# A change to a kernel

A Trainium2 kernel in raw Bass. Each change is traced through the code before it is run; then its result is given, and at the end why.

## The inputs

From the reference program:

~~~python
kernel_name = 'mk_hybrid_d2_jaxref_r8_81f2cd'
~~~

The reference program's inputs, by name, type and shape:

~~~text
L0_attn_a_x: float32 [32, 256, 128]
L0_attn_a_W_dq: float32 [32, 128]
L0_attn_a_W_uq: float32 [128, 32]
L0_attn_a_W_dkv: float32 [32, 128]
L0_attn_a_W_uk: float32 [128, 32]
L0_attn_a_W_uv: float32 [128, 32]
L0_attn_a_W_o: float32 [128, 128]
L0_attn_b_Wq: float32 [128, 128]
L0_attn_b_Wk: float32 [128, 128]
L0_attn_b_Wv: float32 [128, 128]
L0_attn_b_Wo: float32 [128, 128]
L0_ffn_gate_w: float32 [8, 128]
L0_ffn_w1: float32 [8, 128, 128]
L0_ffn_b1: float32 [8, 128]
L0_ffn_w2: float32 [8, 128, 128]
L0_ffn_b2: float32 [8, 128]
L0_ffn_w3: float32 [8, 128, 128]
L0_ffn_b3: float32 [8, 128]
L0_ffn_sw1: float32 [256, 128]
L0_ffn_sw2: float32 [256, 128]
L0_ffn_sw3: float32 [128, 256]
L1_attn_a_Wq: float32 [128, 1024]
L1_attn_a_Wk: float32 [128, 1024]
L1_attn_a_Wv: float32 [128, 1024]
L1_attn_a_Wo: float32 [1024, 128]
L1_attn_a_proj: float32 [64, 64]
L1_attn_b_Wq: float32 [128, 128]
L1_attn_b_Wk: float32 [128, 128]
L1_attn_b_Wv: float32 [128, 128]
L1_attn_b_Wb: float32 [128, 4]
L1_attn_b_conv_q_w: float32 [128, 4]
L1_attn_b_conv_k_w: float32 [128, 4]
L1_attn_b_conv_v_w: float32 [128, 4]
L1_attn_b_local_w: float32 [128, 7]
L1_attn_b_mid_w: float32 [128, 25]
L1_attn_b_r_w1: float32 [184, 368]
L1_attn_b_r_b1: float32 [368]
L1_attn_b_r_w2: float32 [368, 16]
L1_attn_b_r_b2: float32 [16]
L1_attn_b_mix_w: float32 [4, 32]
L1_attn_b_onorm_w: float32 [32]
L1_attn_b_Wo: float32 [128, 128]
L1_ffn_gate_w: float32 [128, 8]
L1_ffn_w1: float32 [8, 128, 512]
L1_ffn_w2: float32 [8, 512, 128]
~~~

## The kernel

This version passes the check below. Parts that the changes do not touch are left out, as marked.

~~~python
from contextlib import ExitStack
import numpy as np
import concourse.bass as bass
from concourse import mybir
F32 = mybir.dt.float32
BF16 = mybir.dt.bfloat16
ALU = mybir.AluOpType
ACT = mybir.ActivationFunctionType
AX = mybir.AxisListType
# ... lines 10 to 16 stand in the diff
    def __init__(self, sem, per, credit):
        self.sem, self.per, self.credit = sem, per, per if credit else 0
    def now(self, i, n=None):
        return i * self.per + (self.per if n is None else n) + self.credit
    def last(self, i, n=None):
        assert self.credit
        return i * self.per + (self.per if n is None else n)
class Stage:
    def __init__(self, nc, name):
        self.nc, self.name, self.ctx = nc, name, ExitStack()
        self.counters = []
    def __enter__(self):
        self.ctx.__enter__()
        return self
    def sb(self, name, shape, dt=F32):
        return self.ctx.enter_context(self.nc.sbuf_tensor(f"{self.name}_{name}", shape, dt))
    def ps(self, name, cols, dt=F32):
        return self.ctx.enter_context(self.nc.psum_tensor(f"{self.name}_{name}", [P, cols], dt))
    def semaphore(self, name, per, credit=False):
        s = Counter(self.ctx.enter_context(self.nc.semaphore(f"{self.name}_{name}")), per, credit)
        self.counters.append(s)
        return s
    def chain(self):
        return self.semaphore("vector_chain", 1)
    def give_credits(self, eng):
        for s in self.counters:
            if s.credit:
                eng.sem_inc(s.sem, s.credit)
# ... lines 45 to 51 left out
class Chain:
    def __init__(self, eng, counter):
        self.eng, self.sem, self.n = eng, counter.sem, 0
    def restart(self):
        self.eng.sem_clear(self.sem)
        self.n = 0
    def mark(self, ins):
        self.n += 1
        ins.then_inc(self.sem, 1)
        return self.n
    def need(self, n):
        self.eng.wait_ge(self.sem, n)
    def link(self, ins):
        self.need(self.mark(ins))
def const_table():
# ... lines 67 to 84 left out
    out, at, n = [], {}, 0
    for k, v in parts.items():
        v = np.asarray(v, np.float32).reshape(P, -1)
        at[k] = (n, n + v.shape[1])
# ... lines 89 to 93 left out
    def c(self, name):
        a, b = CONST_AT[name]
        return self.consts[:, a:b]
def residual(sh, vec, c, i, y, done):
    x = sh.x[:, bass.ds(2 * i, 2), :]
    n = c.mark(vec.tensor_tensor(x, x, y, ALU.add))
    c.need(n)
    for k in range(2):
        ins = vec.bn_stats(sh.stats[:, bass.ds(2 * i + k, 1), :], sh.x[:, bass.ds(2 * i + k, 1), :])
    if done is not None:
        ins.then_inc(done.sem, 1)
def front_vector(sh, st, vec, ch, i, xhat):
    for k in range(2):
        ins = vec.tensor_scalar(xhat[:, k, :], sh.x[:, bass.ds(2 * i + k, 1), :],
                                sh.mean[:, bass.ds(2 * i + k, 1)], sh.rstd[:, bass.ds(2 * i + k, 1)],
                                ALU.subtract, ALU.mult)
    return ins
def finish_stats(sh, name):
    nc = sh.nc
    with Stage(nc, name) as st:
# ... lines 114 to 116 left out
        with nc.Block() as block:
            s, mean, rstd = sh.stats, sh.mean[:, 0:sh.tiles], sh.rstd[:, 0:sh.tiles]
            @block.vector
            def _(vec):
                c = Chain(vec, ch)
                vec.tensor_tensor(mean, s[:, :, 1], s[:, :, 4], ALU.add)
                vec.tensor_tensor(var[:], s[:, :, 2], s[:, :, 5], ALU.add)
                c.link(vec.tensor_tensor(dm[:], s[:, :, 1], s[:, :, 4], ALU.subtract))
                c.link(vec.tensor_tensor(dm[:], dm[:], dm[:], ALU.mult))
                c.link(vec.tensor_scalar(dm[:], dm[:], 0.25, LN_EPS, ALU.mult, ALU.add))
                vec.scalar_tensor_tensor(var[:], var[:], 1.0 / D, dm[:], ALU.mult, ALU.add).then_inc(var_ready.sem, 1)
                c.link(vec.tensor_scalar(mean, mean, 0.5, None, ALU.mult))
                vec.wait_ge(std_ready.sem, 1)
                vec.reciprocal(rstd, var[:])
            @block.scalar
            def _(act):
                act.wait_ge(var_ready.sem, 1)
                act.activation(var[:], var[:], ACT.Sqrt).then_inc(std_ready.sem, 1)
def latent_attention(sh, w):
# ... lines 136 to 188 stand in the diff
                    return pe.matmul(out, lhsT, rhs, start=True, stop=True)
                mm(FR[:, 0:128], w["A_wdq"], w["A_wuqT"])
                mm(FR[:, 128:256], w["A_wuqT"], w["A_wdq"])
                mm(FR[0:L, 256:384], w["A_wuv"], w["A_woT"]).then_inc(prep.sem, 1)
                pe.wait_ge(prep_sb.sem, 1)
                mm(O[0:L, 0:128], w["A_wuk"], wqT[:])
                mm(O[:, 128:256], w["A_wdkv"], veff[:]).then_inc(prep.sem, 1)
# ... lines 196 to 274 stand in the diff
                act.copy(wq[:], FR[:, 0:128])
                act.copy(wqT[:], FR[:, 128:256])
                act.copy(veff[:], FR[0:L, 256:384]).then_inc(prep_sb.sem, 1)
                act.wait_ge(prep.sem, 2)
                act.copy(keffT[:], O[0:L, 0:128])
                act.copy(wv[:], O[:, 128:256]).then_inc(prep_sb.sem, 1)
# ... lines 281 to 377 stand in the diff
        xhat, xT = st.sb("xhat", [P, 2, K, P]), st.sb("xT", [P, 2, K * P])
        XT = [st.ps(f"xT_ps{j}", 512) for j in range(2)]
        LG = [st.ps(f"logits_ps{j}", 512) for j in range(2)]
        xhat_ready = st.semaphore("xhat_ready", 2)
        turned, xT_sb = st.semaphore("turned", 2, True), st.semaphore("xT_sb", 2, True)
        scored, scored_sb = st.semaphore("scored", 2, True), st.semaphore("scored_sb", 2, True)
        kept = st.semaphore("kept", 2, True)
        with nc.Block() as block:
            @block.gpsimd
            def _(pool):
                st.give_credits(pool)
                with pool.Fori(0, turns) as i:
                    for j in range(2):
                        pool.wait_ge(xT_sb.sem, xT_sb.now(i, j + 1))
                        if xT_all is not None:
                            pool.tensor_copy(xT_all[:, bass.ds(i * 1024 + 512 * j, 512)], xT[:, j, :]).then_inc(kept.sem, 1)
                        else:
                            pool.sem_inc(kept.sem, 1)
            @block.vector
            def _(vec):
                with vec.Fori(0, turns) as i:
                    for j in range(2):
                        vec.wait_ge(turned.sem, turned.last(i, j + 1))
                        for k in range(K):
                            t = 2 * K * i + K * j + k
                            ins = vec.tensor_scalar(xhat[:, j, k, :], sh.x[:, bass.ds(t, 1), :], sh.mean[:, bass.ds(t, 1)],
                                                    sh.rstd[:, bass.ds(t, 1)], ALU.subtract, ALU.mult)
                        ins.then_inc(xhat_ready.sem, 1)
            @block.tensor
            def _(pe):
                with pe.Fori(0, turns) as i:
                    for j in range(2):
                        pe.wait_ge(xhat_ready.sem, xhat_ready.now(i, j + 1))
                        pe.wait_ge(xT_sb.sem, xT_sb.last(i, j + 1))
                        for k in range(K):
                            ins = pe.transpose(XT[j][:, 128 * k:128 * k + 128], xhat[:, j, k, :], sh.c("ident"))
                        ins.then_inc(turned.sem, 1)
                    for j in range(2):
                        pe.wait_ge(xT_sb.sem, xT_sb.now(i, j + 1))
                        pe.wait_ge(scored_sb.sem, scored_sb.last(i, j + 1))
                        for k in range(K):
                            ins = pe.matmul(LG[j][:, 8 * k:8 * k + 8], xT[:, j, 128 * k:128 * k + 128], gate_w, start=True, stop=True)
                        ins.then_inc(scored.sem, 1)
            @block.scalar
            def _(act):
                with act.Fori(0, turns) as i:
                    for j in range(2):
                        act.wait_ge(turned.sem, turned.now(i, j + 1))
                        act.wait_ge(scored.sem, scored.last(i, j + 1))
                        act.wait_ge(kept.sem, kept.last(i, j + 1))
# ... lines 428 to 431 left out
def softmax8(sh, name, logits, after=None):
    nc, n = sh.nc, sh.tiles
    with Stage(nc, name) as st:
        ch, shifted, expd = st.chain(), st.semaphore("shifted", 1), st.semaphore("expd", 1)
# ... lines 436 to 451 left out
            def _(act):
                act.wait_ge(shifted.sem, 1)
                act.activation(logits[:], logits[:], ACT.Exp).then_inc(expd.sem, 1)
def top2_ffn(sh, w, name):
    nc, NE, NS = sh.nc, 8, sh.seqs
    with ExitStack() as ctx:
# ... lines 458 to 483 left out
        with Stage(nc, name) as st:
            g, picked = st.sb("g", [P, 4, NE]), st.sb("picked", [P, 4, NE], BF16)
            identb, touch = st.sb("identb", [P, P], BF16), st.sb("touch", [P, 1])
# ... lines 487 to 489 left out
            GB, MB, Y = (st.ps(n, 512) for n in ("g_ps", "picked_ps", "y_ps"))
            H = [st.ps("h0_ps", 512), st.ps("h1_ps", 512)]
            X = [st.ps("x0_ps", 512), st.ps("x1_ps", 512)]
            ch = st.chain()
            ready = st.semaphore("ready", 1)
# ... lines 495 to 503 left out
            out_ps, out_read = st.semaphore("out_ps", 1, True), st.semaphore("out_read", 1, True)
            with nc.Block() as block:
# ... lines 506 to 508 left out
                    pool.tensor_copy(identb[:], sh.c("ident")).then_inc(ready.sem, 1)
# ... lines 510 to 515 left out
                def _(pe):
                    pe.wait_ge(ready.sem, 1)
                    with pe.Fori(0, NS // 2) as i:
# ... lines 519 to 569 left out
                        for k in range(4):
                            t = slice(128 * k, 128 * k + 128)
                            for s in range(2):
                                pe.matmul(Y[:, t], hz[:, s, t], w["B_sw3T"][:, 128 * s:128 * s + 128], start=(k == 0 and s == 0), stop=False,
                                          skip_group_check=True)
# ... lines 575 to 605 left out
                def _(vec):
                    c = Chain(vec, ch)
                    with vec.Fori(0, NS // 2) as i:
# ... lines 609 to 611 left out
                        def scale(e):
# ... lines 613 to 657 left out
def linear_attention_small(sh, w):
    nc, NH, HS, NS = sh.nc, 16, 8, sh.seqs
    EPS = 1e-8
    with Stage(nc, "small") as st:
        xhat, xT = st.sb("xhat", [P, 2, P]), st.sb("xT", [P, T])
        e, f = st.sb("e", [P, 2 * T]), st.sb("f", [P, 2 * T])
        neg = st.sb("neg", [P, 2 * T])
        q_h, k_t = st.sb("q_h", [P, 4, T]), st.sb("k_t", [P, T])
        v_pad, state = st.sb("v_pad", [P, 2, NH * (P + HS)]), st.sb("state", [P, P])
# ... lines 667 to 669 left out
        S = st.ps("scores", 2048)
        FR, QK, O, Y = (st.ps(n, 512) for n in ("front_ps", "qk_ps", "o_ps", "y_ps"))
        ch = st.chain()
        ready, mask_ready = st.semaphore("ready", 1), st.semaphore("mask_ready", 1)
        xhat_ready = st.semaphore("xhat_ready", 1)
        xT_ps, xT_sb = st.semaphore("xT_ps", 1), st.semaphore("xT_sb", 1)
        qk_ps, v_ps, v_sb = st.semaphore("qk_ps", 1), st.semaphore("v_ps", 1), st.semaphore("v_sb", 1)
        neg_ready, elu_in, f_ready, q_ready = (st.semaphore(n, 1) for n in ("neg_ready", "elu_in", "f_ready", "q_ready"))
# ... lines 678 to 680 left out
        scored, masked, summed = st.semaphore("scored", 4), st.semaphore("masked", 4, True), st.semaphore("summed", 4, True)
        y_ready, out_ps, out_read = st.semaphore("y_ready", 1, True), st.semaphore("out_ps", 1), st.semaphore("out_read", 1, True)
        with nc.Block() as block:
            @block.gpsimd
            def _(pool):
                st.give_credits(pool)
                pool.tensor_copy(upto_all[:, 0:P], sh.c("upto_f"))
                pool.memset(upto_all[:, P:T], 1.0).then_inc(mask_ready.sem, 1)
                pool.memset(v_pad[:], 0.0).then_inc(ready.sem, 1)
            @block.tensor
            def _(pe):
                def mm(out, lhsT, rhs, start=True, stop=True, **k):
                    return pe.matmul(out, lhsT, rhs, start=start, stop=stop, **k)
                def turn_x():
                    for k in range(2):
                        ins = pe.transpose(FR[:, 128 * k:128 * k + 128], xhat[:, k, :], sh.c("ident"))
                    ins.then_inc(xT_ps.sem, 1)
                def project_qk():
                    mm(QK[:, 0:T], w["C_wqT"], xT[:])
                    mm(QK[:, T:2 * T], w["C_wkT"], xT[:]).then_inc(qk_ps.sem, 1)
                def project_v():
                    for k in range(2):
                        ins = mm(FR[:, T + 128 * k:T + 128 * k + 128], xT[:, 128 * k:128 * k + 128], w["C_wvT"])
                    ins.then_inc(v_ps.sem, 1)
# ... lines 705 to 710 left out
                with pe.Fori(0, NS) as i:
                    def scores(u):
                        k, jp = u // 2, u % 2
# ... lines 714 to 718 left out
                        for j in (2 * jp, 2 * jp + 1):
                            for r in range(4):
                                c0 = 512 * j + 128 * r
# ... lines 722 to 768 left out
                def take_x():
                    act.copy(xT[:], FR[:, 0:T]).then_inc(xT_sb.sem, 1)
# ... lines 771 to 797 left out
                        ins = vec.tensor_scalar(q_h[:, r, :], f[:, 0:T], sh.c("head_rows")[:, r:r + 1], None, ALU.mult)
# ... lines 799 to 829 left out
def linear_attention_large(sh, w):
    nc, NH, HS, NS = sh.nc, 16, 64, sh.seqs
    NU = NH // 2
    EPS = 1e-6
    V1 = HS + 1
    with Stage(nc, "large") as st:
        wqp, wkp = st.sb("wqp", [P, NH * HS]), st.sb("wkp", [P, NH * HS])
        xhat, xT = st.sb("xhat", [P, 2, P]), st.sb("xT", [P, T])
# ... lines 838 to 840 left out
        den, y, yT = st.sb("den", [P, 2, 4]), st.sb("y", [P, 2, 2, 2, HS]), st.sb("yT", [P, 2, T])
        S = st.ps("scores", 2048)
        QK, O, YT, Y = (st.ps(n, 512) for n in ("qk_ps", "o_ps", "yT_ps", "y_ps"))
        ch = st.chain()
        ready = st.semaphore("ready", 1)
        prep, prep_sb = st.semaphore("prep", 1), st.semaphore("prep_sb", 1)
        xhat_ready = st.semaphore("xhat_ready", 1)
        xT_ps, xT_sb = st.semaphore("xT_ps", 1), st.semaphore("xT_sb", 1)
        v_ps, v_sb = st.semaphore("v_ps", 4), st.semaphore("v_sb", 4, True)
        qk_ps = st.semaphore("qk_ps", NU)
        neg_ready = st.semaphore("neg_ready", NU)
        elu_in, f_ready = st.semaphore("elu_in", NU), st.semaphore("f_ready", NU, True)
        scored, masked, summed = st.semaphore("scored", NU, True), st.semaphore("masked", NU, True), st.semaphore("summed", NU, True)
        y_ready, turned, turned_sb = st.semaphore("y_ready", NU, True), st.semaphore("turned", NU, True), st.semaphore("turned_sb", NU, True)
        projected = st.semaphore("projected", NU, True)
        out_read = st.semaphore("out_read", 1, True)
# ... lines 857 to 863 left out
            def _(pool):
                st.give_credits(pool)
                pool.memset(v1[:, :, :, HS:V1], 1.0)
                pool.memset(mask3[:, 1, :], 1.0)
                pool.tensor_copy(mask3[:, 0, :], sh.c("upto_f"))
                pool.tensor_copy(mask3[:, 2, :], sh.c("upto_f")).then_inc(ready.sem, 1)
# ... lines 870 to 879 left out
                def turn_x():
                    for k in range(2):
                        ins = pe.transpose(QK[:, 128 * k:128 * k + 128], xhat[:, k, :], sh.c("ident"))
                    ins.then_inc(xT_ps.sem, 1)
# ... lines 884 to 963 left out
                def take_x():
                    act.copy(xT[:], QK[:, 0:T]).then_inc(xT_sb.sem, 1)
# ... lines 966 to 979 left out
                    def take_v(n):
                        act.wait_ge(v_ps.sem, v_ps.now(i, n + 1))
                        act.copy(v1[:, n // 2, 8 * (n % 2):8 * (n % 2) + 8, 0:HS], (O, YT)[n % 2][:].rearrange("p (h d) -> p h d", h=8)).then_inc(v_sb.sem, 1)
# ... lines 983 to 1011 left out
                    def mask(p):
                        vec.wait_ge(scored.sem, scored.now(i, p + 1))
                        prev(vec, summed, i, p - 1)
                        vec.tensor_tensor(A[:, p % 2].rearrange("p a (b t) -> p a b t", b=3),
                                          S[:, 1024 * (p % 2):1024 * (p % 2) + 1024].rearrange("p (a b t) -> p a b t", a=2, b=4)[:, :, 0:3, :],
                                          mask3[:].unsqueeze(1).broadcast_to([P, 2, 3, P]), ALU.mult).then_inc(masked.sem, 1)
# ... lines 1018 to 1038 left out
def expert_choice_ffn(sh, w, name):
    nc, NE, NS = sh.nc, 8, sh.seqs
# ... lines 1041 to 1043 left out
    rows = min(16, NS) * NE
    groups = NS * NE // rows
    per_group = rows // NE
    with ExitStack() as ctx:
# ... lines 1048 to 1052 left out
        with Stage(nc, name + "_pick") as st:
# ... lines 1054 to 1056 left out
            PT, ST = st.ps("pT_ps", groups * T), st.ps("slots_ps", 1024)
            pk = st.sb("pk", [P, 2, NS * NE])
            ch, split = st.chain(), st.semaphore("split", 1)
            turned, turned_sb = st.semaphore("turned", 1), st.semaphore("turned_sb", 1)
# ... lines 1061 to 1080 left out
                def _(act):
                    act.wait_ge(turned.sem, 1)
                    act.copy(pT[:].rearrange("p g t -> p (g t)"), PT[0:rows, :]).then_inc(turned_sb.sem, 1)
# ... lines 1084 to 1109 left out
            xhat = st.sb("xhat", [P, 4, P])
# ... lines 1111 to 1124 left out
            turned, turned_sb = st.semaphore("turned", NE, True), st.semaphore("turned_sb", NE, True)
# ... lines 1126 to 1134 left out
                def _(pool):
                    st.give_credits(pool)
# ... lines 1137 to 1156 left out
                        def turn(e):
                            prev(pe, turned_sb, i, e)
                            for k in range(2):
                                ins = pe.transpose(TR[:, P * k:P * k + P], selp[:, k, e].rearrange("p s c -> p (s c)"), sh.c("ident"))
                            ins.then_inc(turned.sem, 1)
# ... lines 1162 to 1264 left out
    nc, NH, HS, NS = sh.nc, 4, 32, sh.seqs
# ... lines 1266 to 1276 left out
        prep, prep_sb, ready = (st.semaphore(n, 1) for n in ("prep", "prep_sb", "ready"))
        class Lane:
            def __init__(self, q):
                def sb(name, shape):
                    return st.sb(f"{name}{q}", shape)
# ... lines 1282 to 1284 left out
                self.xhat, self.xT = sb("xhat", [P, 2, P]), sb("xT", [P, TAPS - 1 + T])
# ... lines 1286 to 1307 left out
                self.oT, self.xR = sb("oT", [P, T]), sb("xR", [P, T])
                self.ps = st.ps(f"banks{q}", 2048)
                self.B = [self.ps[:, 512 * b:512 * b + 512] for b in range(4)]
                self.out_read = sem("out_read", 1, True)
# ... lines 1312 to 1372 left out
                def turn_x(L):
                    for k in range(2):
                        ins = pe.transpose(L.B[2][:, col(k)], L.xhat[:, k, :], ident)
                    ins.then_inc(L.xT_ps.sem, 1)
# ... lines 1377 to 1518 left out
                def take_x(L):
                    act.copy(L.xT[:, TAPS - 1:TAPS - 1 + T], L.B[2][:, 0:T]).then_inc(L.xT_sb.sem, 1)
# ... lines 1521 to 1528 left out
                def take_qk(n):
                    for L in lanes:
                        act.wait_ge(L.qk_turned.sem, n)
                        act.copy(L.qk_t[:].rearrange("p n k d -> p (n k d)"), L.B[2][:]).then_inc(L.qkt_sb.sem, 1)
# ... lines 1533 to 1602 left out
                    ins = vec.tensor_scalar(diag[:, tau, :], sh.c("ident"), w["G_mid"][:, tau:tau + 1], None, ALU.mult)
# ... lines 1604 to 1647 left out
                            vec.tensor_tensor(mats(L.A[:, f]), four[:, :, 0:P], over("before", NH), ALU.mult)
# ... lines 1649 to 1652 left out
                        vec.tensor_tensor(mats(L.Um), mats(L.Um), over("ident", 8), ALU.add).then_inc(L.first_u.sem, 1)
# ... lines 1654 to 1792 left out
    sh = Shared()
    sh.nc, sh.seqs = nc, x_in.shape[0]
    sh.tiles = x_in.shape[0] * T // P
    with ExitStack() as ctx:
        def sb(name, shape, dt=F32):
            return ctx.enter_context(nc.sbuf_tensor(name, shape, dt))
        sh.x = sb("x", [P, sh.tiles + PAD, D])
        sh.stats = sb("stats", [P, sh.tiles, 6])
        sh.mean, sh.rstd = sb("mean", [P, sh.tiles + PAD]), sb("rstd", [P, sh.tiles + PAD])
        sh.consts = sb("consts", list(const_in.shape))
# ... lines 1803 to 1816 left out
                def _(sync):
                    for n in range(parts):
                        sync.dma_start(sh.x[:, n * step:(n + 1) * step, :], xv[:, n * step:(n + 1) * step, :]).then_inc(x_in_sb[n].sem, 16)
                @block.scalar
                def _(act):
                    act.dma_start(sh.consts[:], const_in).then_inc(weights_sb.sem, 16)
                    for k, a in weights_in.items():
                        act.dma_start(w[k][:], a).then_inc(weights_sb.sem, 16)
                    act.wait_ge(weights_sb.sem, 16 * (1 + len(w)))
# ... lines 1826 to 1846 left out
                def _(sync):
                    sync.dma_start(out.rearrange("s (k p) d -> p (s k) d", p=P), sh.x[:, 0:sh.tiles, :]).then_inc(stored.sem, 16)
                    sync.wait_ge(stored.sem, 16)
# ... lines 1850 to 1867 left out
~~~

## The check

Each version is built for the chip and then run in the instruction-level simulator with its race detector on. The run must end, and the outputs must be finite and agree with the reference within bounds. A version can fail by a data race, a semaphore race, a deadlock, NaN or inf, wrong values, a read of memory that it has not written, or a refusal by the build. The simulator fills memory that was never written with NaN and refuses most reads of bytes that still belong to an earlier tile.

## Change 1, to the kernel above

~~~diff
--- before.py
+++ after.py
@@ -10,7 +10,7 @@
 P = 128
 D = 128
 T = 256
-PAD = 4
+PAD = 6
 LN_EPS = 1e-5
 NEG = -1e30
 class Counter:
@@ -136,53 +136,60 @@
     nc, NH, HS, L = sh.nc, 16, 8, 32
     SCALE = float(HS) ** -0.5
     NS = sh.seqs
+    GROUPS, SLOT, VW = 6, 32, 201
     with Stage(nc, "latent") as st:
         wq, wqT, keffT, veff = (st.sb("wq", [P, P]), st.sb("wqT", [P, P]), st.sb("keffT", [L, P]), st.sb("veff", [L, P]))
         wk, wv = st.sb("wk", [P, P]), st.sb("wv", [P, P])
-        identb, negb = st.sb("identb", [P, P], BF16), st.sb("negb", [P, P], BF16)
+        identb, negb = st.sb("identb", [P, P], BF16), st.sb("negb", [P, 4, P], BF16)
+        minus, lane, warm = st.sb("minus", [P, P]), st.sb("lane", [P, 4]), st.sb("warm", [P, 1])
         xhat, xT = st.sb("xhat", [P, 2, P]), st.sb("xT", [P, T])
-        q_h, k_f = st.sb("q_h", [P, 4, T]), st.sb("k_f", [P, T])
-        v_pad = st.sb("v_pad", [P, 2, NH * (P + HS)])
-        probs = st.sb("probs", [P, 2, 1024])
-        probsT = st.sb("probsT", [P, 2, 1024])
-        mx, rs = st.sb("mx", [P, 6, 8]), st.sb("rs", [P, 2, NH])
-        yT, y = st.sb("yT", [P, T]), st.sb("y", [P, 2, NH, HS])
-        S = st.ps("scores", 2048)
-        PT = st.ps("probsT_ps", 1024)
+        q_f = [st.sb(f"q_f{s}", [P, T]) for s in range(2)]
+        k_h = [st.sb(f"k_h{s}", [P, 4, T]) for s in range(2)]
+        q_h = [st.sb(f"q_h{s}", [P, 4, T]) for s in range(2)]
+        k_f = [st.sb(f"k_f{s}", [P, T]) for s in range(2)]
+        k_s = st.sb("k_s", [P, T])
+        v_pad = [st.sb(f"v_pad{s}", [P, 2, 3 * VW]) for s in range(2)]
+        probs = [st.sb(f"probs{u}", [P, NH, P]) for u in range(3)]
+        mx, part = st.sb("mx", [P, 2, P]), st.sb("part", [P, 2, NH])
+        nmB = st.sb("nmB", [P, 2, 4, P])
+        oT, rs, y = st.sb("oT", [P, 2 * T]), st.sb("rs", [P, 2, GROUPS, 3]), st.sb("y", [P, 2, 3, GROUPS, HS])
+        R = st.ps("ring", 3072)
         FR = st.ps("front_ps", 512)
         O = st.ps("out_ps", 512)
         ch = st.chain()
-        prep = st.semaphore("prep", 1)
-        prep_sb = st.semaphore("prep_sb", 1)
-        zeroed = st.semaphore("zeroed", 1)
+        prep, prep_sb = st.semaphore("prep", 1), st.semaphore("prep_sb", 1)
+        laid, zeroed = st.semaphore("laid", 1), st.semaphore("zeroed", 1)
         xhat_ready = st.semaphore("xhat_ready", 1)
-        xT_ps, xT_sb = st.semaphore("xT_ps", 1), st.semaphore("xT_sb", 1)
-        qk_ps, v_ps = st.semaphore("qk_ps", 1), st.semaphore("v_ps", 1)
-        q_ready, k_ready, v_ready = (st.semaphore(n, 1) for n in ("q_ready", "k_ready", "v_ready"))
-        scored = st.semaphore("scored", 6)
-        shifted = st.semaphore("shifted", 6, True)
-        expd = st.semaphore("expd", 6)
-        added = st.semaphore("added", 6, True)
-        turned = st.semaphore("turned", 6, True)
-        turned_sb = st.semaphore("turned_sb", 6, True)
-        summed = st.semaphore("summed", 6, True)
-        yT_sb, y_turned = st.semaphore("yT_sb", 1), st.semaphore("y_turned", 1)
-        out_read = st.semaphore("out_read", 1, True)
-        def unit(u):
-            g, jp = u // 2, u % 2
-            if g == 0:
-                return 0, [(j, r, [(0, j * 512 + r * 128)]) for j in (2 * jp, 2 * jp + 1) for r in range(4)]
-            return 1, [(j, 2 * (g - 1) + r, [(0, j * 512 + r * 256), (1, j * 512 + r * 256 + 128)])
-                       for j in (2 * jp, 2 * jp + 1) for r in range(2)]
-        def by_head(u, ap):
-            g, jp = u // 2, u % 2
-            rows = (0, 4) if g == 0 else (2 * g - 2, 2 * g)
-            return ap.rearrange("p (j r) -> p j r", r=4)[:, 2 * jp:2 * jp + 2, rows[0]:rows[1]]
+        xT_ps, xT_sb, qk_ps, v_ps, v_sb = (st.semaphore(n, 1) for n in ("xT_ps", "xT_sb", "qk_ps", "v_ps", "v_sb"))
+        qk_sb, kh_ready, qh_ready = (st.semaphore(n, 1) for n in ("qk_sb", "kh_ready", "qh_ready"))
+        scored, reduced = st.semaphore("scored", 6), st.semaphore("reduced", 6)
+        mx_ready, mx_turned, lowered = (st.semaphore(n, 1) for n in ("mx_ready", "mx_turned", "lowered"))
+        shifted, expd, masked = st.semaphore("shifted", 6), st.semaphore("expd", 6), st.semaphore("masked", 4)
+        pool_step = st.semaphore("pool_step", 1)
+        summed = st.semaphore("summed", 3)
+        oT_sb, y_turned, out_read = (st.semaphore(n, 1) for n in ("oT_sb", "y_turned", "out_read"))
+        S_SLOT = ((0, 1), (1, 2), (2, 0))
+        T_SLOT = ((2, 0), (0, 1), (1, 2))
+        S_TILES = ((0, 0), (1, 0), (1, 1))
+        T_TILES = ((0, 0), (0, 1), (1, 1))
+        def bank(slot, j):
+            return R[:, 1024 * slot + 512 * (j % 2):1024 * slot + 512 * (j % 2) + 512]
+        def pair(slot):
+            return R[:, 1024 * slot:1024 * slot + 1024].rearrange("p (h t) -> p h t", h=8)
+        def until(eng, counter, n, m=None):
+            count = counter.now(n, m)
+            if not isinstance(count, int) or count > 0:
+                eng.wait_ge(counter.sem, count)
+        def pairs(eng, seq):
+            seq(0, 0)
+            seq(1, 1)
+            if NS > 2:
+                with eng.Fori(1, NS // 2) as i:
+                    for s in range(2):
+                        seq(2 * i + s, s)
+        def started(n):
+            return not isinstance(n, int) or n >= 0
         with nc.Block() as block:
-            @block.gpsimd
-            def _(pool):
-                st.give_credits(pool)
-                pool.memset(v_pad[:], 0.0).then_inc(zeroed.sem, 1)
             @block.tensor
             def _(pe):
                 def mm(out, lhsT, rhs):
@@ -196,79 +203,143 @@
                 pe.wait_ge(prep_sb.sem, 2)
                 mm(O[:, 256:384], w["A_wdkv"], keffT[:]).then_inc(prep.sem, 1)
                 pe.wait_ge(prep_sb.sem, 3)
-                def turn_x():
+                def turn_x(n):
+                    until(pe, xhat_ready, n)
+                    until(pe, v_sb, n - 1)
                     for k in range(2):
                         ins = pe.transpose(FR[:, 128 * k:128 * k + 128], xhat[:, k, :], sh.c("ident"))
                     ins.then_inc(xT_ps.sem, 1)
-                def project_qk():
+                def project_qk(n):
+                    until(pe, xT_sb, n)
                     mm(FR[:, 0:T], wq[:], xT[:])
                     mm(FR[:, T:2 * T], wk[:], xT[:]).then_inc(qk_ps.sem, 1)
-                def project_v():
+                def project_v(n):
+                    until(pe, qk_sb, n)
                     for k in range(2):
                         ins = mm(FR[:, 128 * k:128 * k + 128], xT[:, 128 * k:128 * k + 128], wv[:])
                     ins.then_inc(v_ps.sem, 1)
-                pe.wait_ge(xhat_ready.sem, 1)
-                turn_x()
-                pe.wait_ge(xT_sb.sem, 1)
-                project_qk()
-                with pe.Fori(0, NS) as i:
-                    def scores(u):
-                        tq, heads = unit(u)
-                        if u < 2:
-                            pe.wait_ge(shifted.sem, shifted.last(i, u + 5))
-                        else:
-                            pe.wait_ge(shifted.sem, shifted.now(i, u - 1))
-                        for j, r, cols in heads:
-                            c0, n = cols[0][1], 128 * len(cols)
-                            pe.matmul(S[:, c0:c0 + n], q_h[32 * j:32 * j + 32, r, 128 * tq:128 * tq + 128],
-                                      k_f[32 * j:32 * j + 32, 0:n], start=True, stop=True)
-                            ins = pe.matmul(S[:, c0 + n - 128:c0 + n], identb[:], negb[:], start=False, stop=True, skip_group_check=True)
-                        ins.then_inc(scored.sem, 1)
-                    def turn(u):
-                        pe.wait_ge(expd.sem, expd.now(i, u + 1))
-                        if u:
-                            pe.wait_ge(turned_sb.sem, turned_sb.now(i, u))
-                        else:
-                            pe.wait_ge(turned_sb.sem, turned_sb.last(i))
-                        for b in range(8):
-                            ins = pe.transpose(PT[:, 128 * b:128 * b + 128], probs[:, u % 2, 128 * b:128 * b + 128], sh.c("ident"))
-                        ins.then_inc(turned.sem, 1)
-                    def values(u):
-                        pe.wait_ge(turned_sb.sem, turned_sb.now(i, u + 1))
-                        tq, heads = unit(u)
-                        b = 0
-                        for j, r, cols in heads:
-                            h = 4 * j + r
-                            for tk, _ in cols:
-                                ins = pe.matmul(O[:, 128 * tq:128 * tq + 128], v_pad[:, tk, P * h:P * h + P], probsT[:, u % 2, 128 * b:128 * b + 128],
-                                                start=(b == 0 and u in (0, 2)), stop=(b == 7 and u in (1, 5)), skip_group_check=True)
-                                b += 1
-                        ins.then_inc(summed.sem, 1)
-                    pe.wait_ge(q_ready.sem, q_ready.now(i))
-                    pe.wait_ge(k_ready.sem, k_ready.now(i))
-                    scores(0)
-                    scores(1)
-                    project_v()
-                    for u in range(6):
-                        turn(u)
-                        if u + 2 < 6:
-                            scores(u + 2)
-                        if u == 1:
-                            pe.wait_ge(v_ready.sem, v_ready.now(i))
-                            pe.wait_ge(out_read.sem, out_read.last(i))
-                        if u:
-                            values(u - 1)
-                        if u == 2:
-                            pe.wait_ge(xhat_ready.sem, i + 2)
-                            turn_x()
-                        if u == 3:
-                            pe.wait_ge(xT_sb.sem, i + 2)
-                            project_qk()
-                    values(5)
-                    pe.wait_ge(yT_sb.sem, yT_sb.now(i))
+                def score_slot_free(u, p, n):
+                    if (u, p) == (0, 0):
+                        until(pe, reduced, n - 1, 6)
+                    elif (u, p) == (0, 1):
+                        until(pe, reduced, n - 1, 6)
+                        until(pe, expd, n - 2, 5)
+                    elif (u, p) == (1, 0):
+                        until(pe, reduced, n, 2)
+                    elif (u, p) == (1, 1):
+                        until(pe, expd, n - 1, 1)
+                    elif (u, p) == (2, 0):
+                        until(pe, reduced, n, 4)
+                    else:
+                        until(pe, reduced, n, 1)
+                        until(pe, expd, n - 1, 3)
+                def probs_slot_free(u, p, n):
+                    if (u, p) == (0, 0):
+                        until(pe, expd, n - 1, 6)
+                    elif (u, p) == (0, 1):
+                        until(pe, reduced, n + 1, 1)
+                    elif (u, p) == (1, 0):
+                        until(pe, expd, n, 2)
+                    elif (u, p) == (1, 1):
+                        until(pe, reduced, n + 1, 3)
+                    elif (u, p) == (2, 0):
+                        until(pe, expd, n, 4)
+                    else:
+                        until(pe, reduced, n + 1, 5)
+                def hide_later(u, n):
+                    for j in range(4):
+                        if j % 2 == 0:
+                            score_slot_free(u, j // 2, n)
+                        pe.matmul(bank(S_SLOT[u][j // 2], j), identb[:], negb[:].rearrange("p r t -> p (r t)"), start=True, stop=False)
+                def scores(u, n, s):
+                    until(pe, kh_ready, n)
+                    tq, tk = S_TILES[u]
+                    for j in range(4):
+                        if u == 1 and j % 2 == 0:
+                            score_slot_free(u, j // 2, n)
+                        rows = slice(32 * j, 32 * j + 32)
+                        ins = pe.matmul(bank(S_SLOT[u][j // 2], j).rearrange("p (r t) -> p r t", r=4), q_f[s][rows, 128 * tq:128 * tq + 128],
+                                        k_h[s][rows, :, 128 * tk:128 * tk + 128], start=(u == 1), stop=True)
+                        if j % 2:
+                            ins.then_inc(scored.sem, 1)
+                def turn_max(n):
+                    until(pe, mx_ready, n)
                     for k in range(2):
-                        ins = pe.transpose(O[:, 128 * k:128 * k + 128], yT[:, 128 * k:128 * k + 128], sh.c("ident"))
+                        ins = pe.transpose(FR[:, T + 128 * k:T + 128 * k + 128], mx[:, k, :], sh.c("ident"))
+                    ins.then_inc(mx_turned.sem, 1)
+                def probabilities(u, n, s):
+                    until(pe, lowered, n)
+                    until(pe, qh_ready, n)
+                    tk, tq = T_TILES[u]
+                    for j in range(4):
+                        if j % 2 == 0:
+                            probs_slot_free(u, j // 2, n)
+                        rows = slice(32 * j, 32 * j + 32)
+                        pe.matmul(bank(T_SLOT[u][j // 2], j).rearrange("p (r t) -> p r t", r=4), k_f[s][rows, 128 * tk:128 * tk + 128],
+                                  q_h[s][rows, :, 128 * tq:128 * tq + 128], start=True, stop=False)
+                    for j in range(4):
+                        rows = slice(32 * j, 32 * j + 32)
+                        ins = pe.matmul(bank(T_SLOT[u][j // 2], j).rearrange("p (r t) -> p r t", r=4), minus[rows, :], nmB[rows, tq, :, :],
+                                        start=False, stop=True)
+                        if j % 2:
+                            ins.then_inc(shifted.sem, 1)
+                def values(u, n, s):
+                    if u == 0:
+                        until(pe, masked, n, 2)
+                        until(pe, v_sb, n)
+                        until(pe, out_read, n - 1)
+                    elif u == 1:
+                        until(pe, expd, n, 4)
+                    else:
+                        until(pe, masked, n, 4)
+                    tk, tq = T_TILES[u]
+                    for h in (0, 1, 2, 3, 4, 5, 8, 9, 6, 7, 14, 15, 10, 11, 12, 13):
+                        t, g = h // GROUPS, h % GROUPS
+                        at = T * (g // 4) + 128 * tq
+                        ins = pe.matmul(O[32 * (g % 4):32 * (g % 4) + 32, at:at + 128],
+                                        v_pad[s][:, tk, GROUPS * SLOT * t + SLOT * g:GROUPS * SLOT * t + SLOT * g + SLOT], probs[u][:, h, :],
+                                        start=(u == 0 and h < 4), stop=True, skip_group_check=True)
+                    ins.then_inc(summed.sem, 1)
+                def turn_y(n):
+                    until(pe, oT_sb, n)
+                    for k in range(2):
+                        for b in range(2):
+                            ins = pe.transpose(O[:, T * k + 128 * b:T * k + 128 * b + 128], oT[:, T * b + 128 * k:T * b + 128 * k + 128], sh.c("ident"))
                     ins.then_inc(y_turned.sem, 1)
+                def seq(n, s):
+                    project_v(n + 1)
+                    hide_later(0, n + 1)
+                    turn_max(n)
+                    scores(0, n + 1, 1 - s)
+                    if started(n - 1):
+                        values(2, n - 1, 1 - s)
+                    probabilities(0, n, s)
+                    if started(n - 1):
+                        turn_y(n - 1)
+                    until(pe, lowered, n)
+                    turn_x(n + 2)
+                    scores(1, n + 1, 1 - s)
+                    values(0, n, s)
+                    probabilities(1, n, s)
+                    hide_later(2, n + 1)
+                    project_qk(n + 2)
+                    scores(2, n + 1, 1 - s)
+                    values(1, n, s)
+                    probabilities(2, n, s)
+                pe.wait_ge(laid.sem, 1)
+                turn_x(0)
+                project_qk(0)
+                project_v(0)
+                turn_x(1)
+                hide_later(0, 0)
+                scores(0, 0, 0)
+                scores(1, 0, 0)
+                hide_later(2, 0)
+                scores(2, 0, 0)
+                project_qk(1)
+                pairs(pe, seq)
+                values(2, NS - 1, 1)
+                turn_y(NS - 1)
             @block.scalar
             def _(act):
                 act.wait_ge(prep.sem, 1)
@@ -281,97 +352,153 @@
                 act.wait_ge(prep.sem, 3)
                 act.copy(identb[:], sh.c("ident"))
                 act.copy(wk[:], O[:, 256:384])
-                act.copy(negb[:], sh.c("neg_after")).then_inc(prep_sb.sem, 1)
-                def take_x():
+                act.activation(warm[:], sh.c("ident")[:, 0:1], ACT.Exp)
+                act.copy(negb[:], sh.c("neg_after").unsqueeze(1).broadcast_to([P, 4, P])).then_inc(prep_sb.sem, 1)
+                def take_x(n):
+                    until(act, xT_ps, n)
                     act.copy(xT[:], FR[:, 0:T]).then_inc(xT_sb.sem, 1)
-                def take_k():
-                    act.copy(k_f[:], FR[:, T:2 * T]).then_inc(k_ready.sem, 1)
-                def take_v():
-                    act.copy(v_pad[:].rearrange("p a (h s) -> p a h s", h=NH)[:, :, :, 0:HS],
-                             FR[:, 0:T].rearrange("p (a h d) -> p a h d", a=2, h=NH)).then_inc(v_ready.sem, 1)
+                def take_qk(n, s):
+                    until(act, qk_ps, n)
+                    act.copy(q_f[s][:], FR[:, 0:T])
+                    until(act, qh_ready, n - 1)
+                    act.copy(k_s[:], FR[:, T:2 * T]).then_inc(qk_sb.sem, 1)
+                def take_v(n, s):
+                    until(act, v_ps, n)
+                    until(act, lowered, n - 1)
+                    until(act, summed, n - 2)
+                    pad = v_pad[s][:].rearrange("p a (t s) -> p a t s", t=3)
+                    for a in range(2):
+                        v = FR[:, 128 * a:128 * a + 128].rearrange("p (h d) -> p h d", h=NH)
+                        act.copy(pad[:, a, 0:2, 0:GROUPS * SLOT].rearrange("p t (g s) -> p t g s", s=SLOT)[:, :, :, 0:HS],
+                                 v[:, 0:12, :].rearrange("p (t g) d -> p t g d", t=2))
+                        ins = act.copy(pad[:, a, 2, 0:4 * SLOT].rearrange("p (g s) -> p g s", s=SLOT)[:, :, 0:HS], v[:, 12:16, :])
+                    ins.then_inc(v_sb.sem, 1)
+                def expo(u, n):
+                    for p in range(2):
+                        until(act, shifted, n, 2 * u + p + 1)
+                        act.activation(probs[u][:, 8 * p:8 * p + 8, :], pair(T_SLOT[u][p]), ACT.Exp, scale=SCALE).then_inc(expd.sem, 1)
+                def take_out(n):
+                    until(act, summed, n)
+                    act.copy(oT[:, 0:T], O[:, 0:T])
+                    act.copy(oT[0:64, T:2 * T], O[0:64, T:2 * T]).then_inc(oT_sb.sem, 1)
+                def seq(n, s):
+                    if started(n - 1):
+                        take_out(n - 1)
+                    take_v(n + 1, 1 - s)
+                    expo(0, n)
+                    take_x(n + 2)
+                    expo(1, n)
+                    take_qk(n + 2, s)
+                    expo(2, n)
+                take_x(0)
                 act.wait_ge(zeroed.sem, 1)
-                act.wait_ge(xT_ps.sem, 1)
-                take_x()
-                act.wait_ge(q_ready.sem, 1)
-                take_k()
-                with act.Fori(0, NS) as i:
-                    def expo(u):
-                        act.wait_ge(shifted.sem, shifted.now(i, u + 1))
-                        act.activation(probs[:, u % 2, :], probs[:, u % 2, :], ACT.Exp, scale=SCALE).then_inc(expd.sem, 1)
-                    def evac(u):
-                        act.wait_ge(turned.sem, turned.now(i, u + 1))
-                        if u >= 2:
-                            act.wait_ge(summed.sem, summed.now(i, u - 1))
-                        else:
-                            act.wait_ge(summed.sem, summed.last(i, u + 5))
-                        act.copy(probsT[:, u % 2, :], PT[:]).then_inc(turned_sb.sem, 1)
-                    expo(0)
-                    act.wait_ge(v_ps.sem, v_ps.now(i))
-                    act.wait_ge(summed.sem, summed.last(i))
-                    take_v()
-                    for u in range(6):
-                        if u + 1 < 6:
-                            expo(u + 1)
-                        evac(u)
-                        if u == 3:
-                            act.wait_ge(xT_ps.sem, i + 2)
-                            act.wait_ge(v_ps.sem, v_ps.now(i))
-                            take_x()
-                    act.wait_ge(q_ready.sem, i + 2)
-                    act.wait_ge(scored.sem, scored.now(i, 6))
-                    take_k()
-                    act.wait_ge(summed.sem, summed.now(i, 6))
-                    act.copy(yT[:], O[:, 0:T]).then_inc(yT_sb.sem, 1)
+                take_qk(0, 0)
+                take_v(0, 0)
+                take_x(1)
+                take_qk(1, 1)
+                pairs(act, seq)
+                take_out(NS - 1)
+            @block.gpsimd
+            def _(pool):
+                def spread_k(n, s):
+                    until(pool, qk_sb, n)
+                    pool.sem_inc(pool_step.sem, 1)
+                    for r in range(4):
+                        ins = pool.tensor_scalar(k_h[s][:, r, :], k_s[:], sh.c("head_rows")[:, r:r + 1], None, ALU.mult)
+                    ins.then_inc(kh_ready.sem, 1)
+                def spread_q(n, s):
+                    until(pool, shifted, n - 2)
+                    pool.sem_inc(pool_step.sem, 1)
+                    pool.tensor_copy(k_f[s][:], k_s[:])
+                    for r in range(4):
+                        ins = pool.tensor_scalar(q_h[s][:, r, :], q_f[s][:], sh.c("head_rows")[:, r:r + 1], None, ALU.mult)
+                    ins.then_inc(qh_ready.sem, 1)
+                def mask(u, n):
+                    for p in range(2):
+                        until(pool, expd, n, 2 * u + p + 1)
+                        pool.sem_inc(pool_step.sem, 1)
+                        at = probs[u][:, 8 * p:8 * p + 8, :]
+                        pool.affine_select(at, at, [[0, 8], [1, P]], ALU.is_ge, 0.0, base=0, channel_multiplier=-1).then_inc(masked.sem, 1)
+                def seq(n, s):
+                    mask(0, n)
+                    spread_k(n + 2, s)
+                    mask(2, n)
+                    spread_q(n + 2, s)
+                pool.memset(minus[:], -1.0)
+                pool.memset(mx[:], 0.0)
+                pool.memset(oT[:, T:2 * T], 0.0).then_inc(laid.sem, 1)
+                for s in range(2):
+                    ins = pool.memset(v_pad[s][:], 0.0)
+                ins.then_inc(laid.sem, 1)
+                pool.wait_ge(laid.sem, 2)
+                for s in range(2):
+                    ones = v_pad[s][:].rearrange("p a (t s) -> p a t s", t=3)
+                    for a in range(2):
+                        pool.memset(ones[:, a, 0:2, 0:GROUPS * SLOT].rearrange("p t (g s) -> p t g s", s=SLOT)[:, :, :, HS:HS + 1], 1.0)
+                        for g in range(4, GROUPS):
+                            at = GROUPS * SLOT + SLOT * g + 2 * (HS + 1) + HS
+                            pool.memset(v_pad[s][:, a, at:at + 1], 1.0)
+                        ins = pool.memset(ones[:, a, 2, 0:4 * SLOT].rearrange("p (g s) -> p g s", s=SLOT)[:, :, HS:HS + 1], 1.0)
+                ins.then_inc(zeroed.sem, 1)
+                spread_k(0, 0)
+                spread_q(0, 0)
+                spread_k(1, 1)
+                spread_q(1, 1)
+                pairs(pool, seq)
             @block.vector
             def _(vec):
                 c = Chain(vec, ch)
-                def take_q():
-                    for r in range(4):
-                        ins = vec.tensor_scalar(q_h[:, r, :], FR[:, 0:T], sh.c("head_rows")[:, r:r + 1], None, ALU.mult)
-                    ins.then_inc(q_ready.sem, 1)
-                front_vector(sh, st, vec, c, 0, xhat).then_inc(xhat_ready.sem, 1)
-                vec.wait_ge(qk_ps.sem, 1)
-                take_q()
-                with vec.Fori(0, NS) as i:
+                def normalize(n):
+                    until(vec, xT_ps, n - 1)
+                    front_vector(sh, st, vec, c, n, xhat).then_inc(xhat_ready.sem, 1)
+                def maxima(u, n):
+                    for p in range(2):
+                        until(vec, scored, n, 2 * u + p + 1)
+                        if u == 0:
+                            out = mx[:, 0, :].rearrange("p (j s) -> p j s", s=SLOT)[:, 2 * p:2 * p + 2, 0:4]
+                        else:
+                            out = part[:, u - 1, 8 * p:8 * p + 8].rearrange("p (j r) -> p j r", r=4)
+                        ins = vec.tensor_reduce(out, pair(S_SLOT[u][p]).rearrange("p (j r) t -> p j r t", r=4), AX.X, ALU.max)
+                        ins.then_inc(reduced.sem, 1)
+                def combine(n):
+                    until(vec, reduced, n)
+                    vec.tensor_tensor(mx[:, 1, :].rearrange("p (j s) -> p j s", s=SLOT)[:, :, 0:4], part[:, 0, :].rearrange("p (j r) -> p j r", r=4),
+                                      part[:, 1, :].rearrange("p (j r) -> p j r", r=4), ALU.max).then_inc(mx_ready.sem, 1)
+                def lower(n):
+                    until(vec, mx_turned, n)
+                    vec.tensor_tensor(nmB[:], FR[:, T:2 * T].rearrange("p (k t) -> p k t", k=2).unsqueeze(2).broadcast_to([P, 2, 4, P]),
+                                      lane[:].unsqueeze(1).unsqueeze(3).broadcast_to([P, 2, 4, P]), ALU.mult).then_inc(lowered.sem, 1)
+                def finish(n):
+                    until(vec, y_turned, n)
+                    o = O[:].rearrange("p (k g s) -> p k g s", k=2, s=SLOT)[:, :, 0:GROUPS, 0:3 * (HS + 1)].rearrange("p k g (t s) -> p k g t s", t=3)
+                    c.link(vec.reciprocal(rs[:], o[:, :, :, :, HS]))
+                    for k in range(2):
+                        m = vec.tensor_tensor(y[:, k].rearrange("p t g d -> p g t d"), o[:, k, :, :, 0:HS], rs[:, k].unsqueeze(3).broadcast_to([P, GROUPS, 3, HS]), ALU.mult)
+                    m.then_inc(out_read.sem, 1)
+                    until(vec, out_read, n)
+                    residual(sh, vec, c, n, y[:].rearrange("p a t g d -> p a (t g d)")[:, :, 0:P], None)
+                def seq(n, s):
                     c.restart()
-                    vec.wait_ge(out_read.sem, out_read.last(i))
-                    def add(u):
-                        h = 4 if u < 2 else 2
-                        vec.wait_ge(expd.sem, expd.now(i, u + 1))
-                        vec.tensor_reduce(by_head(u, rs[:, unit(u)[0], :]), probs[:, u % 2, :].rearrange("p (j r s) -> p j r s", j=2, r=h),
-                                          AX.X, ALU.add).then_inc(added.sem, 1)
-                    for u in range(6):
-                        tq, heads = unit(u)
-                        n = len(heads)
-                        s = S[:, 1024 * (u % 2):1024 * (u % 2) + 1024].rearrange("p (h s) -> p h s", h=n)
-                        vec.wait_ge(scored.sem, scored.now(i, u + 1))
-                        c.link(vec.tensor_reduce(mx[:, u, 0:n], s, AX.X, ALU.max))
-                        if u >= 2:
-                            vec.wait_ge(turned.sem, turned.now(i, u - 1))
-                            vec.wait_ge(added.sem, added.now(i, u - 1))
-                        else:
-                            vec.wait_ge(turned.sem, turned.last(i, u + 5))
-                            vec.wait_ge(added.sem, added.last(i, u + 5))
-                        vec.tensor_tensor(probs[:, u % 2, :].rearrange("p (h s) -> p h s", h=n), s,
-                                          mx[:, u, 0:n].unsqueeze(2).broadcast_to([P, n, 1024 // n]),
-                                          ALU.subtract).then_inc(shifted.sem, 1)
-                        if u:
-                            add(u - 1)
-                        if u == 1:
-                            vec.wait_ge(xT_ps.sem, xT_ps.now(i))
-                            front_vector(sh, st, vec, c, i + 1, xhat).then_inc(xhat_ready.sem, 1)
-                    vec.wait_ge(qk_ps.sem, i + 2)
-                    vec.wait_ge(scored.sem, scored.now(i, 6))
-                    take_q()
-                    add(5)
-                    vec.wait_ge(added.sem, added.now(i, 6))
-                    c.link(vec.reciprocal(rs[:], rs[:]))
-                    vec.wait_ge(y_turned.sem, y_turned.now(i))
-                    o = O[:, 0:T].rearrange("p (a h d) -> p a h d", a=2, h=NH)
-                    for k in range(2):
-                        m = c.mark(vec.tensor_tensor(y[:, k], o[:, k], rs[:, k].unsqueeze(2).broadcast_to([P, NH, HS]), ALU.mult))
-                    c.need(m)
-                    residual(sh, vec, c, i, y[:].rearrange("p a h d -> p a (h d)"), out_read)
+                    lower(n)
+                    maxima(0, n + 1)
+                    normalize(n + 2)
+                    if started(n - 1):
+                        finish(n - 1)
+                    maxima(1, n + 1)
+                    maxima(2, n + 1)
+                    combine(n + 1)
+                for r in range(4):
+                    ins = vec.tensor_reduce(lane[:, r:r + 1], sh.c("ident").rearrange("p (j s) -> p s j", s=SLOT)[:, r, :], AX.X, ALU.add)
+                c.link(ins)
+                normalize(0)
+                normalize(1)
+                maxima(0, 0)
+                maxima(1, 0)
+                maxima(2, 0)
+                combine(0)
+                pairs(vec, seq)
+                c.restart()
+                finish(NS - 1)
 def gate(sh, name, gate_w, logits, xT_all):
     nc, turns, K = sh.nc, sh.seqs // 4, 4
     with Stage(nc, name) as st:
~~~

### Trace

1. Hunks in order.
 - `PAD = 6`: lengthens `sh.x`, `sh.mean`, `sh.rstd` by two tiles.
 - Declarations: new buffers (`negb` [P,4,P], `minus`, `lane`, doubled `q_f/k_h/q_h/k_f/v_pad`, three `probs`, `nmB`, `oT`). PSUM becomes `R` (6 banks) + `FR` + `O` = 8. Every credit counter goes; `until` skips counts of 0 or less.
 - PE: `turn_x`, `project_*`, slot guards, `hide_later`, `scores`, `turn_max`, `probabilities`, `values`, `turn_y`, software-pipelined in `seq`.
 - ACT: `take_*`, `expo`, `take_out`. Pool: `spread_k`, `spread_q`, `mask`, memsets. Vector: `maxima`, `combine`, `lower`, `finish`.

2. Indices. `normalize(n+2)` at n=NS-1 reads tiles up to 2(NS+1)+1 = 2NS+3; the buffer holds 2NS+6. The lines that fill the pad are left out, so its contents are not judged. `pairs` gives 0, 1, then 2i+s, so parity equals s throughout.

3. Start-up, by numbers. PE waits `laid` 1; `minus`, `mx` and the zeroed half of `oT` precede it on Pool, one core per partition range, in order. `turn_x(0)` needs xhat_ready 1; ACT `take_x(0)`, then `zeroed`, then `take_qk(0)`. `spread_k(0)` meets qk_sb 1. `scores(1,0,0)` waits reduced 2 for slot 1, supplied by `maxima(0,0)`. `expd.now(-1,1)` = -5 is skipped. `take_qk(1,1)` waits qh_ready 1 from `spread_q(0,0)`, whose shifted wait is -6 and skipped. No circle in the prologue.

4. Ring slots, middle trip n. Order of use:
 - Slot 0: S0p0(n+1), T0p1(n) after reduced(n+1,1), T1p0(n) after expd(n,2), S2p1(n+1) after expd(n,3).
 - Slot 1: S0p1, S1p0 after reduced 2, T1p1 after reduced 3, T2p0 after expd 4, then S0p1(n+2) after expd(n,5).
 - Slot 2: T0p0 after expd(n-1,6), S1p1 after expd(n,1), S2p0 after reduced 4, T2p1 after reduced 5.
 Each guard names the previous tenant's reader. For n=0, T0p0 follows S2p0(0) directly with expd skipped; `until(pe, lowered, n)` closes that, since lowering follows all six reductions.

5. Does `FR` get two engines at once? `project_v(n+1)` waits qk_sb(n+1). `turn_max(n)` then writes columns 256-511 of the same bank ACT might read in `take_v(n+1)`. ACT's `until(act, lowered, n - 1)`, with argument n+1, is lowered(n), after both the transpose and the Vector read. `turn_x(n+2)` waits v_sb(n+1) and lowered(n). The bank is serial.

6. `O`: `values(0,n)` waits out_read(n-1); `turn_y` waits oT_sb; ACT waits all three `summed`; Vector waits y_turned. No reader overlaps a writer or another reader.
 Flags: h=0..3 start the four quadrants at columns 0-127. The Trainium skill's PSUM page says such a start clears the whole bank on the quadrants written only, so one start does not harm another. h=4,5 at column 256 and u=1 at column 128 find clear bits and overwrite; later heads add. Every start precedes any accumulation.

7. `v_pad` layout. Head t,g sits at 201t+32g; the slice begins at 192t+32g, so the offset is 9t: rows 0-7/8, 9-16/17, 18-25/26. Missing heads 16, 17 get a one at 192+32g+26, inside the t=1 slice, so their denominator is positive, not zero. Largest slice end is 512 of 603. Other columns are zeroed before `zeroed`. After `turn_y`, query columns are T*k+32g+9t+d, which matches `finish`; `y` in (t,g,d) order puts heads 0-15 in the first 128 columns.

8. Shift arithmetic. `maxima` puts head 4j+r at column 32j+r; transposed, it is row 32j+r. `lane[p,r]` is 1 where p%32==r, so `minus` times `nmB` subtracts that head's maximum from each query column. Tiles (0,0),(1,1) get the hide mask for maxima; T tiles 0 and 2 are masked after exp by `affine_select`, keeping t-p>=0. Could the unmasked exp overflow? An excess score near 250 (88 / 0.354) would be needed; normalized inputs make that unlikely.

9. Reuse across trips. `nmB`: `lower(n)` follows mx_turned(n), issued after `probabilities(2,n-1)`; the Trainium skill's TensorE page says matmuls complete in program order. `probs[u]`: ACT's `take_out(n-1)` waits all of summed(n-1) before `expo(0,n)`. `v_pad[1-s]`: the same wait. `k_s`: qh_ready(n+1). `q_f[s]`: qk_ps(n+2) follows `probabilities(0,n)`, which waited qh_ready(n). `k_h[s]`: qk_sb(n+2) follows `scores(2,n)`. `q_h/k_f`: shifted(n). `oT`: summed(n-1) follows `turn_y(n-2)`. `xT`: xT_ps(n+2) follows `project_v(n+1)`. All are held.

10. Vector's own dependencies: `lane` and `rs` are linked; `combine` waits reduced; `residual` waits out_read(n), then its mark. `c.restart()` clears only after `need(2)` or, initially, the linked `lane`. `pool_step` has increments and no wait. Each waited counter has one incrementing engine.

11. Cycle search in seq(n). PE `probabilities(0)` needs reduced(n+1,1), after `lower(n)` and `scores(0,n+1)`, both already issued. `turn_x(n+2)` needs `normalize(n+2)`, placed before `finish` on Vector, and v_sb from ACT before `expo(0,n)`. `values(0,n)` needs `mask(0,n)`, placed before Pool's `spread_k(n+2)`, which waits for later PE work. `values(2,n-1)` needs `mask(2,n-1)` from Pool's previous trip. No back edge. In the last trip phantom sequences NS and NS+1 are fed by the same loops; the tail supplies summed, oT_sb, y_turned.

12. Legality. Moving widths are 512, one bank each; row bases 0/32/64/96; Pool touches only SBUF; each Vector operation has at most one PSUM tensor and four dimensions. Row tiles share no bank while unsynchronised: j maps to its own bank in the pair. The new latent buffers total about 70 KB; the full space sum cannot be formed.

13. Weighing: no fault found. The riskiest access is `turn_max` into the other half of `FR` beside `take_v`, closed by ACT's `lowered` wait. Residual risk lies in unseen pad initialisation and builder checks of the new operands. The forecast is a pass.

Verdict before the run: it passes the check (chance of passing: 79 in 100).

### Result

The version passed the check. It also gave the right result on a Trainium2 chip.

## Why change 1 passed

A near version failed with a data race:

~~~text
RaceCondition: Serialization hazard (Pool instruction with Q7 core 4 writing SBUF partitions 64-79 then Pool instruction with Q7 core 0 writing SBUF partitions 64-79): the earlier instruction is Pool instruction #6 and engine Pool is only synchronized with Pool instructions through #4 when the current instruction issues; two Q7 cores both reading, or both writing, the same 16 SBUF partitions at the same time can corrupt data and hang the Pool engine (seen on trn2 hardware). Make the Pool engine wait for the earlier instruction's completion before it issues the current one.
Earlier instruction:
I-1140 :  PL Memset out=[dt.float32@latent_mx_set:[[256, 128], [1, 256]]] mode=Const constant=0 
[cut]
~~~

From that version to this one:

~~~diff
--- before.py
+++ after.py
@@ -166,4 +166,5 @@
         mx_ready, mx_turned, lowered = (st.semaphore(n, 1) for n in ("mx_ready", "mx_turned", "lowered"))
         shifted, expd, masked = st.semaphore("shifted", 6), st.semaphore("expd", 6), st.semaphore("masked", 4)
+        pool_step = st.semaphore("pool_step", 1)
         summed = st.semaphore("summed", 3)
         oT_sb, y_turned, out_read = (st.semaphore(n, 1) for n in ("oT_sb", "y_turned", "out_read"))
@@ -402,4 +403,5 @@
                 def spread_k(n, s):
                     until(pool, qk_sb, n)
+                    pool.sem_inc(pool_step.sem, 1)
                     for r in range(4):
                         ins = pool.tensor_scalar(k_h[s][:, r, :], k_s[:], sh.c("head_rows")[:, r:r + 1], None, ALU.mult)
@@ -407,4 +409,5 @@
                 def spread_q(n, s):
                     until(pool, shifted, n - 2)
+                    pool.sem_inc(pool_step.sem, 1)
                     pool.tensor_copy(k_f[s][:], k_s[:])
                     for r in range(4):
@@ -414,4 +417,5 @@
                     for p in range(2):
                         until(pool, expd, n, 2 * u + p + 1)
+                        pool.sem_inc(pool_step.sem, 1)
                         at = probs[u][:, 8 * p:8 * p + 8, :]
                         pool.affine_select(at, at, [[0, 8], [1, P]], ALU.is_ge, 0.0, base=0, channel_multiplier=-1).then_inc(masked.sem, 1)
@@ -423,8 +427,9 @@
                 pool.memset(minus[:], -1.0)
                 pool.memset(mx[:], 0.0)
-                pool.memset(oT[64:128, T:2 * T], 0.0).then_inc(laid.sem, 1)
+                pool.memset(oT[:, T:2 * T], 0.0).then_inc(laid.sem, 1)
                 for s in range(2):
-                    pool.memset(v_pad[s][:], 0.0)
-                pool.wait_ge(laid.sem, 1)
+                    ins = pool.memset(v_pad[s][:], 0.0)
+                ins.then_inc(laid.sem, 1)
+                pool.wait_ge(laid.sem, 2)
                 for s in range(2):
                     ones = v_pad[s][:].rearrange("p a (t s) -> p a t s", t=3)
~~~

The easiest place to break is the Pool prologue, where several memsets run in a row with no wait between them. The passing version writes `pool.memset(oT[:, T:2 * T], 0.0)`, which starts at partition 0 like `minus` and `mx`. Every Q7 core therefore serves the same 16 partitions in all three.

The near version wrote `oT[64:128, T:2 * T]`. Cores are counted from an operand's start partition, so core 0 served partitions 64-79 there, while core 4 could still be writing them for the `mx` memset. The message names that earlier memset (`latent_mx_set`) and the two cores. The later instruction is cut, but the message puts its core 0 at partitions 64-79, so it starts at 64; the `oT` memset comes next after `mx` and is the only printed Pool instruction of this stage that starts there. The Trainium skill's GPSIMD page agrees that consecutive Pool instructions are no barrier.

Zeroing rows 0-63 as well is harmless: ACT's copy into `oT[0:64, T:2 * T]` comes after its `zeroed` wait and overwrites them. `pool.wait_ge(laid.sem, 2)` also makes the `v_pad` zeros complete before the ones; what that wait prevents by itself was not run.

The trace in hindsight. No step that the verdict rests on proved false, but step 12's "Moving widths are 512" holds only for the matmuls into `R`: `values` moves 128 columns and `project_qk` 256. Step 3 came nearest to the cause with "one core per partition range, in order", but it never quoted the full-height `oT` slice or noted that a start at 64 would shift the cores. Step 13 ranked the `FR` bank first instead. Its closing line does hold: `until(act, lowered, n - 1)` called for n+1 waits for lowered(n).

Recounted and right: 2NS+3 against 2NS+6 tiles, the slot order, the 9t offsets, the slice end of 512 in 603, and about 70 KB of buffers.

Step 2 left the pad's contents to unseen lines, and step 8 judged the exp overflow by likelihood. The passing run settles the pad, the overflow for the test's inputs, and the builder checks; the chip run gave the right result as well.

To carry over. When adjacent Pool instructions with no wait between them write SBUF, compare the start partitions of their operands, even for different tensors: where their partitions overlap, a start at 64 beside a start at 0 gives the same partitions to different Q7 cores.
